# A change to a kernel

A Trainium2 kernel in raw Bass for eight cores. Each change is traced through the code before it is run; then its result is given, and at the end why.

## The inputs

From the reference program:

~~~python
kernel_name = 'mk_decoder_postln_d2_seqx_r8_d0ede3'
~~~

The reference program's inputs, by name, type and shape, before any split over the cores:

~~~text
x: float32 [16, 64, 512]
ctx_4096: float32 [16, 64, 512]
L0_attn_weight_qkv: float32 [6144, 512]
L0_attn_weight_proj: float32 [512, 4096]
L0_xattn_Wq: float32 [512, 512]
L0_xattn_bq: float32 [512]
L0_xattn_Wk: float32 [512, 512]
L0_xattn_bk: float32 [512]
L0_xattn_Wv: float32 [512, 512]
L0_xattn_bv: float32 [512]
L0_xattn_interference: float32 [16, 4, 4]
L0_xattn_amp: float32 [1]
L0_xattn_Wo: float32 [512, 512]
L0_xattn_bo: float32 [512]
L0_ffn_W_base: float32 [512, 512]
L0_ffn_b_base: float32 [512]
L0_ffn_W_router: float32 [8, 512]
L0_ffn_b_router: float32 [8]
L0_ffn_lora_A: float32 [8, 512, 16]
L0_ffn_lora_B: float32 [8, 16, 512]
L1_attn_Wq: float32 [4096, 512]
L1_attn_Wk: float32 [1024, 512]
L1_attn_Wv: float32 [1024, 512]
L1_attn_Wo: float32 [512, 4096]
L1_xattn_Wq: float32 [512, 512]
L1_xattn_bq: float32 [512]
L1_xattn_Wk: float32 [512, 128]
L1_xattn_bk: float32 [128]
L1_xattn_Wv: float32 [512, 128]
L1_xattn_bv: float32 [128]
L1_xattn_Wo: float32 [512, 512]
L1_xattn_bo: float32 [512]
L1_ffn_router_w: float32 [512, 16]
L1_ffn_router_b: float32 [16]
L1_ffn_router_bias: float32 [16]
L1_ffn_ew1: float32 [16, 512, 128]
L1_ffn_eb1: float32 [16, 128]
L1_ffn_ew2: float32 [16, 512, 128]
L1_ffn_eb2: float32 [16, 128]
L1_ffn_ew3: float32 [16, 128, 512]
L1_ffn_eb3: float32 [16, 512]
L1_ffn_sw1: float32 [512, 256]
L1_ffn_sb1: float32 [256]
L1_ffn_sw2: float32 [512, 256]
L1_ffn_sb2: float32 [256]
L1_ffn_sw3: float32 [256, 512]
L1_ffn_sb3: float32 [512]
~~~

## The kernel

This version passes the check below. Parts that the changes do not touch are left out, as marked.

~~~python
from contextlib import ExitStack
import numpy as np
import concourse.bass as bass
from concourse import mybir
F32 = mybir.dt.float32
F32R = mybir.dt.float32r
ALU = mybir.AluOpType
ACT = mybir.ActivationFunctionType
AX = mybir.AxisListType
CORES = 8
P = 128
SEQ_A, SEQ_B, DM = 16, 64, 512
BATCHES = SEQ_A // CORES
KC = DM // P
# ... lines 15 to 25 left out
BLOCK = 1024
# ... lines 27 to 30 left out
def wait(engine, semaphore, value):
    if value > 0:
        engine.wait_ge(semaphore, value)
def three_pass(pe, out, s_hi, s_lo, m_hi, m_lo, start, stop):
    pe.matmul(out, s_hi, m_hi, start=start, stop=False, skip_group_check=True)
    pe.matmul(out, s_hi, m_lo, start=False, stop=False, skip_group_check=True)
    return pe.matmul(out, s_lo, m_hi, start=False, stop=stop, skip_group_check=True)
# ... lines 38 to 41 left out
class WeightStream:
    def __init__(self, nc, ctx, flat):
        self.nc, self.flat = nc, flat
        self.raw = ctx.enter_context(nc.sbuf_tensor("w_raw", [P, RAW_SLOTS, BLOCK], F32))
        self.w_hi = ctx.enter_context(nc.sbuf_tensor("w_hi", [P, SPLIT_SLOTS, BLOCK], F32R))
        self.w_lo = ctx.enter_context(nc.sbuf_tensor("w_lo", [P, SPLIT_SLOTS, BLOCK], F32R))
# ... lines 48 to 50 left out
        self.widths, self.used_by, self.offset, self.split_at, self.split = [], [], [0], {}, []
        self.n_load = 0
    def block(self, width, used_by, split=False):
        n = len(self.widths)
        self.widths.append(width)
        self.used_by.append(used_by)
        self.offset.append(self.offset[-1] + P * width)
        if split:
            self.split_at[n] = len(self.split)
            self.split.append(n)
        return n
# ... lines 62 to 70 left out
    def arrived(self, engine, n):
        engine.wait_ge(self.loaded[n % RAW_SLOTS], 16 * (n // RAW_SLOTS + 1))
    def high(self, act, n):
        m, w = self.split_at[n], self.widths[n]
        self.arrived(act, n)
        if m >= SPLIT_SLOTS:
            act.wait_ge(*self.used_by[self.split[m - SPLIT_SLOTS]])
        self.nc.scalar.copy(self.w_hi[:, m % SPLIT_SLOTS, 0:w], self.raw[:, n % RAW_SLOTS, 0:w]).then_inc(self.hi_done, 1)
    def low(self, dve, n):
        m, w = self.split_at[n], self.widths[n]
        dve.wait_ge(self.hi_done, m + 1)
        dve.tensor_tensor(self.w_lo[:, m % SPLIT_SLOTS, 0:w], self.raw[:, n % RAW_SLOTS, 0:w],
                          self.w_hi[:, m % SPLIT_SLOTS, 0:w].bitcast(F32), ALU.subtract).then_inc(self.lo_done, 1)
    def ready(self, pe, n):
        if n in self.split_at:
            pe.wait_ge(self.lo_done, self.split_at[n] + 1)
        else:
            self.arrived(pe, n)
    def halves(self, n, start, stop):
        s = self.split_at[n] % SPLIT_SLOTS
        return self.w_hi[:, s, start:stop], self.w_lo[:, s, start:stop]
    def columns(self, n, start, stop):
        return self.raw[:, n % RAW_SLOTS, start:stop]
class Core:
    def __init__(self, nc, ctx, d):
        self.nc, self.d = nc, d
        sb = lambda name, shape, dt=F32: ctx.enter_context(nc.sbuf_tensor(name, shape, dt))
        self.stream = WeightStream(nc, ctx, d["weights"])
        self.x = sb("x", [P, DM])
        self.xT = sb("xT", [P, KC, P])
        self.ident = sb("ident", [P, P])
        self.ctx_raw = sb("ctx_raw", [P, KC, P])
        self.bank = ctx.enter_context(nc.psum_tensor("banks", [P, 8, 512], F32))
        self.sem = lambda name: nc.alloc_semaphore(name=name)
        self.norm_semaphores = [self.sem("norm_" + name) for name in Norm.NAMES]
        self.cross_semaphores = [self.sem("cross_" + name) for name in CrossAttention.NAMES]
        self.still = sb("still", [P, P])
        self.still_set = self.sem("still_set")
        self.eps = sb("eps", [P, 1])
        self.eps_set = self.sem("eps_set")
        self.ident_loaded = self.sem("ident_loaded")
        self.ctx_loaded = self.sem("ctx_loaded")
    def project(self, pe, out, blocks, n, start=True, stop=True, source=None, chunks=range(KC)):
        x = self.xT if source is None else source
        per_block = KC // len(blocks)
        for k in chunks:
            if k % per_block == 0:
                self.stream.ready(pe, blocks[k // per_block])
            col = k % per_block * n
            mm = pe.matmul(out, x[:, k, :], self.stream.columns(blocks[k // per_block], col, col + n),
                           start=start and k == 0, stop=stop and k == KC - 1, skip_group_check=True)
        return mm
    def busy(self, pe, b, n):
        for _ in range(n):
            pe.matmul(self.bank[:, b, 0:P], self.still[:], self.still[:], start=True, stop=True, skip_group_check=True)
    def residual(self, pe, out, start):
        return pe.matmul(out, self.ident[:], self.x[:], start=start, stop=False, skip_group_check=True)
class Norm:
    CHAIN = 6
    HALF = DM // 2
    NAMES = ("step", "dev_done", "normed", "turned", "x_front_done", "x_back_done")
    def __init__(self, core, ctx, name, i, out_bank, turn_banks, out_done):
        self.core, self.nc, self.i = core, core.nc, i
        sb = lambda n, shape: ctx.enter_context(core.nc.sbuf_tensor(f"{name}_{n}", shape, F32))
        self.stats, self.mv = sb("stats", [P, 6]), sb("mv", [P, 2])
        self.neg_half, self.dev, self.rstd, self.newton, self.unused = [sb(n, [P, 1]) for n in ("neg_half", "dev", "rstd", "newton", "unused")]
        self.step, self.dev_done, self.normed, self.turned, self.x_front_done, self.x_back_done = core.norm_semaphores
# ... lines 138 to 140 left out
    def rows(self, dve):
# ... lines 142 to 157 left out
        for h in range(2):
            half = slice(h * self.HALF, (h + 1) * self.HALF)
            nc.vector.tensor_scalar(x[:, half], self.out[:, half], self.mv[:, 0:1], self.rstd[:, 0:1],
                                    ALU.subtract, ALU.mult).then_inc(self.normed, 1)
    def root(self, act, after=None):
# ... lines 163 to 166 left out
    def halves(self, xT, h):
        return xT[:, h * KC // 2:(h + 1) * KC // 2, :].rearrange("p k n -> p (k n)")
# ... lines 169 to 175 left out
    def front(self, act):
        act.wait_ge(self.turned, 2 * self.i + 1)
        self.nc.scalar.copy(self.halves(self.core.xT, 0), self.turn_banks[0]).then_inc(self.x_front_done, 1)
    def back(self, dve):
        dve.wait_ge(self.turned, 2 * self.i + 2)
        self.nc.vector.tensor_copy(self.halves(self.core.xT, 1), self.turn_banks[1]).then_inc(self.x_back_done, 1)
    def ready(self, pe):
        pe.wait_ge(self.x_front_done, self.i + 1)
        pe.wait_ge(self.x_back_done, self.i + 1)
class Constants:
    def __init__(self, core, ctx, name, widths, rows={}):
        self.d = {n: core.d[f"{name}_{n}"] for n in widths}
        self.rows = rows
        self.tensors = {n: ctx.enter_context(core.nc.sbuf_tensor(f"{name}_{n}", [rows.get(n, P), w], F32)) for n, w in widths.items()}
        self.semaphore = core.sem(f"{name}_small_loaded")
        self.loaded = (self.semaphore, 16 * len(widths))
# ... lines 192 to 199 left out
class ColumnAttention:
    def __init__(self, core, ctx):
        self.core, self.nc = core, core.nc
        sb = lambda name, shape, dt=F32, where=ctx: where.enter_context(core.nc.sbuf_tensor(f"l0a_{name}", shape, dt))
        sem = lambda name: core.sem(f"l0a_{name}")
# ... lines 205 to 219 left out
        (self.xq_loaded, self.mask_loaded, self.keys_loaded, self.x_loaded, self.q_done, self.qT_hi_done, self.qT_lo_done, self.absorbed,
         self.qk_even_done, self.qk_odd_done, self.scores_done, self.masked, self.scores_turned, self.top_done, self.shifted, self.exp_done,
         self.total_done, self.inv_done, self.prob_ready, self.zeroed, self.prob_turned, self.pbd_front_done, self.pbd_back_done,
         self.u_front_done, self.u_back_done, self.o_done, self.o_hi_done, self.o_lo_done, self.out_done) = map(sem, names)
        self.averaged = {b: sem(f"averaged{b}") for b in (4, 5, 6, 7)}
        block = core.stream.block
        self.wq, self.wk = {}, {}
        for g in range(GROUPS):
            if g == 0:
                self.wq[g] = [block(DM, (self.q_done, 1)) for _ in range(KC)]
                continue
            first = block(BLOCK, (self.q_done, g + 1))
            if g % 2 == 1:
                self.wk[g // 2] = block(BLOCK, (self.absorbed, KC * (g + 1)), split=True)
            self.wq[g] = [first, block(BLOCK, (self.q_done, g + 1))]
        self.rows = [block(BLOCK, (self.averaged[5], 2 * (i + 1))) for i in range(JS // 2)]
        self.wv, self.wo = [], {}
        for g in range(GROUPS):
            if g % 2 == 0:
                self.wv.append(block(BLOCK, (self.o_done, g + 2)))
            if g > 0:
                self.wo[g - 1] = [block(BLOCK, (self.out_done, 2 * g - 1 + h), split=True) for h in range(2)]
        self.wo[GROUPS - 1] = [block(BLOCK, (self.out_done, 2 * GROUPS - 1 + h), split=True) for h in range(2)]
        self.last = (self.out_done, 2 * GROUPS)
    def sync(self, sp):
        core, d = self.core, self.core.d
        sp.dma_start(core.xT[:].rearrange("p k n -> p (k n)"), d["xqT"]).then_inc(self.xq_loaded, 16)
# ... lines 247 to 256 left out
    def tensor(self, pe):
        core, bank, stream = self.core, self.core.bank, self.core.stream
        def query(g):
            wait(pe, self.qT_lo_done, g - 1)
            per_block = KC // len(self.wq[g])
            for k in range(KC):
                n = self.wq[g][k // per_block]
                if k % per_block == 0:
                    stream.ready(pe, n)
                for h in range(QPG):
                    col = k % per_block * DM + h * HD
                    mm = pe.matmul(bank[:, g % 2, h * P:(h + 1) * P], stream.columns(n, col, col + HD), core.xT[:, k, :],
                                   start=k == 0 and h == 0, stop=k == KC - 1, skip_group_check=True)
            mm.then_inc(self.q_done, 1)
        def absorb(g):
            pe.wait_ge(self.qT_lo_done, g + 1)
            stream.ready(pe, self.wk[g // 2])
            for c in range(KC):
                wait(pe, (self.qk_even_done, self.qk_odd_done)[c % 2], 2 * (g - 1) + c // 2 + 1)
                col = g % 2 * DM + c * P
                w_hi, w_lo = stream.halves(self.wk[g // 2], col, col + P)
                three_pass(pe, bank[:, 4 + c, :], w_hi, w_lo, self.qT_hi[:, g % 2], self.qT_lo[:, g % 2], True, True).then_inc(self.absorbed, 1)
        def scores(q, j):
            wait(pe, self.masked, q - 1)
            for i in range(4):
                pair = QUARTER_PAIRS * q + 4 * j + i
                for c in range(KC):
                    mm = pe.matmul(bank[i * PAIR_KEYS:(i + 1) * PAIR_KEYS, q % 2, j * P:(j + 1) * P],
                                   self.xkT[:, c, pair * PAIR_KEYS:(pair + 1) * PAIR_KEYS],
                                   self.qk[:, c, 4 * pair:4 * pair + 4, :].rearrange("p t h -> p (t h)"),
                                   start=c == 0, stop=c == KC - 1, skip_group_check=True, tile_position=(0, i * PAIR_KEYS))
            if j == 1:
                mm.then_inc(self.scores_done, 1)
        def turn_scores(q):
# ... lines 291 to 293 left out
            wait(pe, self.shifted, q - 1)
# ... lines 295 to 303 left out
        def average(j):
            if j % 2 == 0:
                pe.wait_ge(self.pbd_front_done, j // 2 + 1)
                pe.wait_ge(self.pbd_back_done, j // 2 + 1)
                stream.ready(pe, self.rows[j // 2])
            for c in (2, 3, 0, 1):
                for r in range(2):
                    b, rows = 4 + 2 * (c // 2) + r, slice(64 * r, 64 * (r + 1))
                    if c % 2 == 0:
                        wait(pe, self.u_back_done if c == 2 else self.u_front_done, 2 * (j - 1) + r + 1)
                    col = j % 2 * DM + c * P
                    mm = pe.matmul(bank[:, b, c % 2 * 2 * P:(c % 2 + 1) * 2 * P], stream.columns(self.rows[j // 2], col, col + P)[rows],
                                   self.pbd[rows, j].rearrange("p i n -> p (i n)"), start=True, stop=True,
                                   skip_group_check=True, tile_position=(64 * r, 0))
                    if c % 2 == 1:
                        mm.then_inc(self.averaged[b], 1)
        def values(g):
            wait(pe, self.o_lo_done, g - 1)
            if g % 2 == 0:
                stream.ready(pe, self.wv[g // 2])
            for n, k in enumerate((2, 3, 0, 1)):
# ... lines 325 to 327 left out
                mm = pe.matmul(bank[:, g % 2, :], stream.columns(self.wv[g // 2], col, col + P),
                               self.u[:, k, QPG * g:QPG * (g + 1), :].rearrange("p h n -> p (h n)"),
                               start=n == 0, stop=n == KC - 1, skip_group_check=True)
            mm.then_inc(self.o_done, 1)
        def output(g):
            pe.wait_ge(self.o_lo_done, g + 1)
            for h in range(QPG):
                if h % 2 == 0:
                    stream.ready(pe, self.wo[g][h // 2])
                w_hi, w_lo = stream.halves(self.wo[g][h // 2], h % 2 * DM, (h % 2 + 1) * DM)
                mm = three_pass(pe, bank[:, 2, :], self.oT_hi[:, g % 2, h, :], self.oT_lo[:, g % 2, h, :], w_hi, w_lo,
# ... lines 339 to 390 left out
    def scalar(self, act):
        nc, bank, stream = self.nc, self.core.bank, self.core.stream
        def read_absorbed(g):
            for c in (1, 3):
                act.wait_ge(self.absorbed, KC * g + c + 1)
                nc.scalar.copy(*self.absorbed_keys(g, c)).then_inc(self.qk_odd_done, 1)
        for g in range(GROUPS):
            act.wait_ge(self.q_done, g + 1)
            wait(act, self.absorbed, KC * (g - 1))
            nc.scalar.copy(self.qT_hi[:, g % 2], bank[:, g % 2, :]).then_inc(self.qT_hi_done, 1)
# ... lines 401 to 408 left out
        def read_probs(q):
            act.wait_ge(self.prob_turned, q + 1)
            nc.scalar.copy(*self.diagonal(q, 0))
            nc.scalar.copy(*self.diagonal(q, 1)).then_inc(self.pbd_front_done, 1)
        def read_averages(j):
            for r in range(2):
                act.wait_ge(self.averaged[4 + r], j + 1)
                nc.scalar.copy(*self.averages(j, 0, r)).then_inc(self.u_front_done, 1)
# ... lines 417 to 429 left out
        for g in range(GROUPS):
            act.wait_ge(self.o_done, g + 1)
            wait(act, self.out_done, 2 * (g - 1))
            nc.scalar.copy(*self.by_row(self.oT_hi, g)).then_inc(self.o_hi_done, 1)
            for n in self.next_outputs(g):
                stream.high(act, n)
    def vector_queries(self, dve):
        nc, bank, stream = self.nc, self.core.bank, self.core.stream
# ... lines 438 to 442 left out
        for g in range(GROUPS):
            dve.wait_ge(self.qT_hi_done, g + 1)
            nc.vector.tensor_tensor(self.qT_lo[:, g % 2], bank[:, g % 2, :], self.qT_hi[:, g % 2].bitcast(F32),
                                    ALU.subtract).then_inc(self.qT_lo_done, 1)
# ... lines 447 to 451 left out
    def vector_softmax(self, dve):
        nc, bank = self.nc, self.core.bank
        def mask_scores(q):
            dve.wait_ge(self.scores_done, q + 1)
            wait(dve, self.scores_turned, q - 1)
            nc.vector.tensor_tensor(self.sT[:, q % 2], bank[:, q % 2, 0:2 * P].rearrange("p (j n) -> p j n", j=2),
                                    bcast(self.mask[:], 1, 2), ALU.add).then_inc(self.masked, 1)
        def shift(q):
# ... lines 460 to 463 left out
            nc.vector.tensor_tensor(self.prob[:, q], scores, bcast(self.top[:, q], 2, PAIR_KEYS), ALU.subtract).then_inc(self.shifted, 1)
# ... lines 465 to 501 left out
    def vector_values(self, dve):
        nc, stream = self.nc, self.core.stream
        for n in self.wo[0]:
            stream.low(dve, n)
        for g in range(GROUPS):
            dve.wait_ge(self.o_hi_done, g + 1)
            to, src = self.by_row(self.oT_lo, g)
            nc.vector.tensor_tensor(to, src, self.by_row(self.oT_hi, g)[0].bitcast(F32), ALU.subtract).then_inc(self.o_lo_done, 1)
# ... lines 510 to 518 left out
class CrossAttention:
# ... lines 520 to 524 left out
    def __init__(self, core, ctx, name, mixed, before, small, mix=None):
        self.core, self.nc, self.mixed, self.before, self.small, self.mix = core, core.nc, mixed, before, small, mix
# ... lines 527 to 532 left out
        sb = lambda n, shape, dt=F32: ctx.enter_context(core.nc.sbuf_tensor(f"{name}_{n}", shape, dt))
# ... lines 534 to 554 left out
        self.once, self.past, self.norm = (1, 0, 0) if mixed else (2, DM // 32 // 2, 3)
        block = core.stream.block
# ... lines 557 to 563 left out
    def project_keys(self, pe):
        core = self.core
        pe.wait_ge(core.ctx_loaded, 16)
        core.project(pe, core.bank[:, 0, :], self.wk, DM, source=core.ctx_raw).then_inc(self.k_done, 1)
    def project_values(self, pe, chunks=range(KC)):
        core, bank = self.core, self.core.bank
        mm = core.project(pe, bank[:, 1, 0:self.NV], self.wv, self.NV, source=core.ctx_raw, chunks=chunks)
# ... lines 571 to 576 left out
        bank = self.core.bank
# ... lines 578 to 583 left out
        bank = self.core.bank
# ... lines 585 to 592 left out
    def tensor(self, pe):
        core, bank = self.core, self.core.bank
        pP, pO = bank[:, 4, :], bank[:, 6, :].rearrange("p (c n) -> p c n", c=KC)
        def scores(w):
            wait(pe, self.shifted, self.past + w - 3)
            pe.wait_ge(self.q_ready, self.places + w // 2 + 1)
            for i in range(2):
                place, _, c = self.unit(w, i)
# ... lines 601 to 605 left out
        def turn_probs(w):
            pe.wait_ge(self.prob_ready, self.past + w + 1)
            wait(pe, self.probT_ready, self.past + w)
# ... lines 609 to 611 left out
        def attend(w):
# ... lines 613 to 615 left out
            for i in range(2):
                _, r, c = self.unit(w, i)
# ... lines 618 to 624 left out
        core.project(pe, bank[:, 2, :], self.wq, DM).then_inc(self.q_done, 1)
# ... lines 626 to 656 left out
        core.project(pe, bank[:, 7, :], self.wo, DM, start=False, source=self.oT).then_inc(self.out_done, 1)
    def scalar_keys_rows(self, act):
        nc, bank = self.nc, self.core.bank
        act.wait_ge(self.k_done, self.once)
        nc.scalar.copy(self.k_rows[:], bank[:, 0, :]).then_inc(self.k_read, 1)
    def scalar_value_rows(self, act):
        nc, bank = self.nc, self.core.bank
        if self.mixed:
            act.wait_ge(self.v_done, self.once)
            nc.scalar.copy(self.v_rows[:], bank[:, 1, :]).then_inc(self.v_read, 1)
    def scalar_keys(self, act):
        nc, bank, stream = self.nc, self.core.bank, self.core.stream
# ... lines 669 to 697 left out
    def scalar(self, act):
        nc, core, bank, stream = self.nc, self.core, self.core.bank, self.core.stream
        act.wait_ge(self.q_done, self.once)
        nc.scalar.copy(self.q_rows[:], bank[:, 2, :]).then_inc(self.q_read, 1)
        if self.mixed:
            self.scalar_keys(act)
            self.scalar_values(act)
        def read_probT(w):
            act.wait_ge(self.prob_turned, self.past + w + 1)
            wait(act, self.av_done, self.past + w - 1)
            nc.scalar.copy(self.probT[:, w % 2].rearrange("p i n -> p (i n)"), bank[:, 4, :]).then_inc(self.probT_ready, 1)
        def exponent(w):
            act.wait_ge(self.shifted, self.past + w + 1)
            nc.scalar.activation(self.prob[:, w % 4], self.prob[:, w % 4], ACT.Exp, scale=self.scale).then_inc(self.exp_done, 1)
        for w in range(3):
            exponent(w)
        for w in range(self.W):
            read_probT(w)
            if w + 3 < self.W:
                exponent(w + 3)
        act.wait_ge(self.av_done, self.past + self.W)
        nc.scalar.copy(self.oT[:].rearrange("p c n -> p (c n)"), bank[:, 6, :]).then_inc(self.o_done, 1)
    def vector_context(self, dve):
        nc, bank = self.nc, self.core.bank
# ... lines 722 to 728 left out
        nc, core = self.nc, self.core
# ... lines 730 to 741 left out
    def vector(self, dve):
        nc, core, bank = self.nc, self.core, self.core.bank
        dve.wait_ge(self.q_turned, self.once)
        self.add_bias(self.QT, 4, 2).then_inc(self.qT_done, 1)
        if self.mixed:
            dve.wait_ge(self.v_turned, self.once)
            self.add_bias(self.VT, 5, 1).then_inc(self.vT_done, 1)
            dve.wait_ge(self.q_mixed, self.once)
            queries = bank[:, 7, :].rearrange("p (c n) -> p c n", c=KC)
        else:
            dve.wait_ge(self.qT_done, self.once)
            queries = self.QT[:]
        for place in range(self.U):
            nc.vector.tensor_scalar(self.Qunit[:, :, place, :], queries, self.unit_mask[:, place:place + 1], None,
                                    ALU.mult).then_inc(self.q_ready, 1)
        def soften(ahead, behind):
            if ahead is not None:
                scores = bank[:, ahead % 4, :].rearrange("p (u k) -> p u k", u=8)
                dve.wait_ge(self.scores_done, self.past + ahead + 1)
                nc.vector.tensor_reduce(self.top[:, ahead % 4], scores, AX.X, ALU.max).then_inc(self.top_done, 1)
            if behind is not None:
                dve.wait_ge(self.exp_done, self.past + behind + 1)
                nc.vector.tensor_reduce(self.total[:, behind % 4], self.prob[:, behind % 4], AX.X, ALU.add).then_inc(self.total_done, 1)
            if ahead is not None:
                dve.wait_ge(self.top_done, self.past + ahead + 1)
                wait(dve, self.prob_turned, self.past + ahead - 3)
                nc.vector.tensor_tensor(self.prob[:, ahead % 4], scores, bcast(self.top[:, ahead % 4], 2, SB),
                                        ALU.subtract).then_inc(self.shifted, 1)
            if behind is not None:
                dve.wait_ge(self.total_done, self.past + behind + 1)
                wait(dve, self.prob_ready, self.past + behind - 3)
                nc.vector.reciprocal(self.inv[:, behind % 4], self.total[:, behind % 4]).then_inc(self.inv_done, 1)
        for w in range(self.W + 1):
            soften(w if w < self.W else None, w - 1 if w > 0 else None)
    def gpsimd(self, pool, norm_before):
        nc, core, stream = self.nc, self.core, self.core.stream
# ... lines 778 to 786 left out
class LowRankExperts:
    def __init__(self, core, ctx, name, before, small):
        self.core, self.nc, self.before, self.small = core, core.nc, before, small
        sb = lambda n, shape, dt=F32: ctx.enter_context(core.nc.sbuf_tensor(f"{name}_{n}", shape, dt))
        sem = lambda n: core.sem(f"{name}_{n}")
# ... lines 792 to 796 left out
        (self.x_biased, self.low_rank_done, self.step, self.hw_done, self.hw_turned, self.hwT_done,
         self.base_done, self.out_done) = map(sem, names)
        block = core.stream.block
# ... lines 800 to 803 left out
    def tensor(self, pe):
        core, bank, stream = self.core, self.core.bank, self.core.stream
        core.project(pe, bank[:, 0, 0:2 * P], self.w_low, 2 * P).then_inc(self.low_rank_done, 1)
        core.project(pe, bank[:, 7, :], self.w_base, DM, stop=False).then_inc(self.base_done, 1)
# ... lines 808 to 813 left out
        pe.matmul(bank[:, 7, :], self.hwT[:], stream.columns(self.w_up, 0, DM), start=False, stop=True,
                  skip_group_check=True).then_inc(self.out_done, 1)
    def scalar(self, act):
        nc, bank = self.nc, self.core.bank
        act.wait_ge(self.hw_turned, 1)
        nc.scalar.copy(self.hwT[:], bank[:, 1, 0:P]).then_inc(self.hwT_done, 1)
    def vector(self, dve):
        nc, bank = self.nc, self.core.bank
        def link(n, instruction):
            instruction.then_inc(self.step, 1)
            dve.wait_ge(self.step, n)
        dve.wait_ge(*self.small.loaded)
        dve.wait_ge(self.low_rank_done, 1)
        logits = bank[:, 0, P:2 * P].rearrange("p (e r) -> p e r", r=R0)[:, :, 0]
        link(1, nc.vector.tensor_tensor(self.z[:], logits, self.router_bias[:], ALU.add))
        link(2, nc.vector.max(self.top[:], self.z[:]))
        link(3, nc.vector.tensor_scalar(self.run[:, 0:1], self.top[:, 0:1], -1.0, None, ALU.add))
        for k in range(1, E0):
            link(k + 3, nc.vector.tensor_tensor(self.run[:, k:k + 1], self.run[:, k - 1:k], self.top[:, k:k + 1], ALU.add))
        link(E0 + 3, nc.vector.tensor_tensor(self.run[:], self.run[:], self.inv_k[:], ALU.mult))
        link(E0 + 4, nc.vector.tensor_reduce(self.tau[:], self.run[:], AX.X, ALU.max))
        link(E0 + 5, nc.vector.tensor_scalar(self.weight[:], self.z[:], self.tau[:, 0:1], 0.0, ALU.subtract, ALU.max))
        nc.vector.tensor_tensor(self.hw[:].rearrange("p (e r) -> p e r", r=R0), bank[:, 0, 0:P].rearrange("p (e r) -> p e r", r=R0),
                                bcast(self.weight[:], 2, R0), ALU.mult).then_inc(self.hw_done, 1)
    def gpsimd(self, pool, norm_before):
        nc, core = self.nc, self.core
# ... lines 840 to 842 left out
class RowAttention:
    NQK = (QPG + 1) * P
    def __init__(self, core, ctx, before, small):
        self.core, self.nc, self.before, self.small = core, core.nc, before, small
        sb = lambda name, shape, dt=F32: ctx.enter_context(core.nc.sbuf_tensor(f"l1a_{name}", shape, dt))
        sem = lambda name: core.sem(f"l1a_{name}")
# ... lines 849 to 858 left out
        (self.mask_rounded, self.proj_done, self.rope_read, self.rope_done, self.v_done, self.scores_done, self.top_done, self.shifted,
         self.exp_done, self.total_done, self.inv_done, self.prob_ready, self.prob_turned, self.probT_done, self.av_done,
         self.o_hi_done, self.o_lo_done, self.out_done) = map(sem, names)
        block = core.stream.block
# ... lines 863 to 873 left out
    def tensor(self, pe, cross):
        core, bank, stream = self.core, self.core.bank, self.core.stream
        def project(g):
            to, n = self.projected(g), self.NQK
            if g != 1:
                wait(pe, self.rope_read, g)
                wait(pe, self.v_done, g)
            for k in range(KC):
                if k % 2 == 0:
                    stream.ready(pe, self.wq[g][k // 2])
                for h in range(QPG):
                    col = k % 2 * DM + h * HD
                    pe.matmul(to[:, h * P:(h + 1) * P], stream.columns(self.wq[g][k // 2], col, col + HD), core.xT[:, k, :],
                              start=k == 0 and h == 0, stop=k == KC - 1, skip_group_check=True)
            stream.ready(pe, self.wkv[g])
            for k in range(KC):
                col = k * 2 * HD
                pe.matmul(to[:, n - P:n], stream.columns(self.wkv[g], col, col + HD), core.xT[:, k, :],
                          start=k == 0, stop=k == KC - 1, skip_group_check=True)
                mm = pe.matmul(to[:, n:n + HD], core.xT[:, k, :], stream.columns(self.wkv[g], col + HD, col + 2 * HD),
                               start=False, stop=k == KC - 1, skip_group_check=True)
            mm.then_inc(self.proj_done, 1)
        def scores(g):
            pe.wait_ge(self.rope_done, g + 1)
            wait(pe, self.shifted, g)
            pe.matmul(bank[:, 4, 0:QPG * SB].rearrange("p (h n) -> p h n", h=QPG), self.ident_r[:], bcast(self.mask_r[:], 1, QPG),
                      start=True, stop=False, skip_group_check=True)
            for h in range(QPG):
                for b in range(2):
                    mm = pe.matmul(bank[b * SB:(b + 1) * SB, 4, h * SB:(h + 1) * SB],
                                   self.qkT[:, g % 2, h * P + b * SB:h * P + (b + 1) * SB],
                                   self.qkT[:, g % 2, QPG * P + b * SB:QPG * P + (b + 1) * SB],
                                   start=False, stop=h == QPG - 1, skip_group_check=True)
            mm.then_inc(self.scores_done, 1)
        def turn_probs(g):
            pe.wait_ge(self.prob_ready, g + 1)
            wait(pe, self.probT_done, g)
# ... lines 911 to 914 left out
        def attend(g):
            pe.wait_ge(self.probT_done, g + 1)
            pe.wait_ge(self.v_done, max(g + 1, 2))
            wait(pe, self.o_lo_done, g)
            for b in range(2):
                for odd in range(2):
                    rows = slice(odd * SB, (odd + 1) * SB)
                    to = bank[:, 2 + odd, 0:2 * P].rearrange("p (j b n) -> p j b n", j=2, b=2)[:, :, b, :]
                    mm = pe.matmul(to, self.v[rows, g % 3, odd ^ b, :], self.probT[rows, g % 2, :, b * SB:(b + 1) * SB],
                                   start=b == 0, stop=True, skip_group_check=True, tile_position=(odd * SB, 0))
                    if b == 1:
                        mm.then_inc(self.av_done, 1)
        def output(g, halves=range(2)):
            pe.wait_ge(self.o_lo_done, g + 1)
            for half in halves:
                stream.ready(pe, self.wo[g][half])
                for h in (2 * half, 2 * half + 1):
                    w_hi, w_lo = stream.halves(self.wo[g][half], h % 2 * DM, (h % 2 + 1) * DM)
                    mm = three_pass(pe, bank[:, 7, :], self.oT_hi[:, g % 2, h, :], self.oT_lo[:, g % 2, h, :], w_hi, w_lo,
                                    False, g == GROUPS - 1 and h == QPG - 1)
                mm.then_inc(self.out_done, 1)
        project(0)
        project(1)
        pe.wait_ge(self.mask_rounded, 1)
        for g in range(GROUPS):
            scores(g)
            if g + 2 < GROUPS:
                project(g + 2)
# ... lines 943 to 961 left out
    def scalar(self, act, cross):
        nc, bank, stream = self.nc, self.core.bank, self.core.stream
        def read_v(g):
            act.wait_ge(self.rope_read, g + 1)
            wait(act, self.av_done, 2 * (g - 2))
            v = self.projected(g)[:, self.NQK:self.NQK + HD]
            nc.scalar.copy(self.v[:, g % 3, 0, :], v)
            nc.scalar.copy(self.v[0:SB, g % 3, 1, :], v[SB:P])
            nc.scalar.copy(self.v[SB:P, g % 3, 1, :], v[0:SB]).then_inc(self.v_done, 1)
        def read_attended(g):
            act.wait_ge(self.av_done, 2 * (g + 1))
            wait(act, self.out_done, 2 * (g - 1))
            nc.scalar.copy(*self.attended(self.oT_hi, g)).then_inc(self.o_hi_done, 1)
        act.wait_ge(*self.small.loaded)
        nc.scalar.copy(self.mask_r[:], self.small["mask"][:])
        nc.scalar.copy(self.ident_r[:], self.core.ident[:]).then_inc(self.mask_rounded, 1)
        read_v(0)
        read_v(1)
        for g in range(GROUPS):
            if g > 0:
                read_attended(g - 1)
            act.wait_ge(self.shifted, g + 1)
            nc.scalar.activation(self.prob[:, g % 2], self.prob[:, g % 2], ACT.Exp, scale=float(HD) ** -0.5).then_inc(self.exp_done, 1)
            for n in self.wo[g]:
                stream.high(act, n)
            if g == GROUPS - 2:
                cross.scalar_keys_rows(act)
            act.wait_ge(self.prob_turned, g + 1)
            wait(act, self.av_done, 2 * (g - 1))
            nc.scalar.copy(self.probT[:, g % 2].rearrange("p j n -> p (j n)"), bank[:, 5, 0:2 * P]).then_inc(self.probT_done, 1)
            if g + 2 < GROUPS:
                read_v(g + 2)
        read_attended(GROUPS - 1)
    def attended(self, oT, g):
        return oT[:, g % 2].rearrange("p (j o) n -> p o j n", o=2), self.core.bank[:, 2:4, 0:2 * P].rearrange("p o (j n) -> p o j n", j=2)
    def vector(self, dve, cross):
        nc, bank, stream = self.nc, self.core.bank, self.core.stream
        mid, times = HD // 2, 2 * (QPG + 1)
        def rope(g):
            dve.wait_ge(self.proj_done, g + 1)
            wait(dve, self.rope_done, g - 1)
            qk, cos, sin = [a.rearrange("p (h n) -> p h n", h=times) for a in
                            (self.projected(g)[:, 0:self.NQK], self.by_cos[:, g % 2], self.by_sin[:, g % 2])]
            nc.vector.tensor_tensor(cos, qk, bcast(self.cos[:], 1, times), ALU.mult)
            nc.vector.tensor_tensor(sin[0:mid], qk[mid:HD], bcast(self.sin[mid:HD], 1, times), ALU.mult)
            nc.vector.tensor_tensor(sin[mid:HD], qk[0:mid], bcast(self.sin[0:mid], 1, times), ALU.mult).then_inc(self.rope_read, 1)
        def low_attended(g):
            dve.wait_ge(self.o_hi_done, g + 1)
            to, src = self.attended(self.oT_lo, g)
            nc.vector.tensor_tensor(to, src, self.attended(self.oT_hi, g)[0].bitcast(F32), ALU.subtract).then_inc(self.o_lo_done, 1)
        dve.wait_ge(*self.small.loaded)
        rope(0)
        rope(1)
        for g in range(GROUPS):
            if g > 0:
                low_attended(g - 1)
            scores = bank[:, 4, 0:QPG * SB].rearrange("p (h n) -> p h n", h=QPG)
            dve.wait_ge(self.scores_done, g + 1)
            nc.vector.tensor_reduce(self.top[:, g % 2], scores, AX.X, ALU.max).then_inc(self.top_done, 1)
            dve.wait_ge(self.top_done, g + 1)
            wait(dve, self.prob_turned, g - 1)
            nc.vector.tensor_tensor(self.prob[:, g % 2], scores, bcast(self.top[:, g % 2], 2, SB), ALU.subtract).then_inc(self.shifted, 1)
            dve.wait_ge(self.exp_done, g + 1)
            nc.vector.tensor_reduce(self.total[:, g % 2], self.prob[:, g % 2], AX.X, ALU.add).then_inc(self.total_done, 1)
            dve.wait_ge(self.total_done, g + 1)
            wait(dve, self.prob_ready, g - 1)
            nc.vector.reciprocal(self.inv[:, g % 2], self.total[:, g % 2]).then_inc(self.inv_done, 1)
            for n in self.wo[g]:
                stream.low(dve, n)
            if g + 2 < GROUPS:
                rope(g + 2)
        low_attended(GROUPS - 1)
    def gpsimd(self, pool):
        nc = self.nc
        def rope_add(g):
            pool.wait_ge(self.rope_read, g + 1)
            wait(pool, self.scores_done, g - 1)
# ... lines 1039 to 1047 left out
class RoutedExperts:
    STEPS = 1 + E1 // QUAD
    def __init__(self, core, ctx, name, before, small):
        self.core, self.nc, self.before, self.small = core, core.nc, before, small
        sb = lambda n, shape, dt=F32: ctx.enter_context(core.nc.sbuf_tensor(f"{name}_{n}", shape, dt))
        sem = lambda n: core.sem(f"{name}_{n}")
        self.b1, self.b2, self.b3, self.sb3, self.r_bias, self.s_bias = [small[n] for n in ("b1", "b2", "b3", "sb3", "r_bias", "s_bias")]
        self.before_me = small["before"][:].rearrange("p (i j) -> p i j", i=E1)
        self.score, self.masked, self.rank, self.gate = [sb(n, [P, E1]) for n in ("score", "masked", "rank", "gate")]
        self.stat, self.gmax, self.keep = sb("stat", [P, 1]), sb("gmax", [P, G1]), sb("keep", [P, G1])
# ... lines 1058 to 1078 stand in the diff
        core, bank, stream = self.core, self.core.bank, self.core.stream
        def hidden(s):
            wait(pe, self.a1_done, s - 1)
            wait(pe, self.a2_done, s - 1)
# ... lines 1083 to 1105 stand in the diff
        hidden(1)
        turn_hidden(0)
        for s in range(self.STEPS):
            if s + 2 < self.STEPS:
                hidden(s + 2)
            if s + 1 < self.STEPS:
# ... lines 1112 to 1114 left out
                core.residual(pe, bank[:, 7, :], True)
                pe.wait_ge(self.step, self.GATE_STEPS)
                pe.transpose(bank[0:E1, 6, P:2 * P], self.gate[:], core.ident[:]).then_inc(self.gate_turned, 1)
            output(s)
            if s == 0:
# ... lines 1120 to 1135 stand in the diff
    def vector(self, dve):
        nc, bank = self.nc, self.core.bank
        taken = [0]
        def link(instruction):
            taken[0] += 1
            instruction.then_inc(self.step, 1)
            dve.wait_ge(self.step, taken[0])
        def ranks(values, m, out):
# ... lines 1144 to 1150 left out
        def biased(s):
            col, n = self.columns(s)
            h1, h2 = (bank[:, 0, 0:n], bank[:, 0, n:2 * n]) if s == 0 else (bank[:, s % 2, :], bank[:, 2 + s % 2, :])
            dve.wait_ge(self.h_done, 2 * s + 2)
            wait(dve, self.hid_done, s - 1)
            nc.vector.tensor_tensor(self.a1[:, s % 2, 0:n], h1, self.b1[:, col], ALU.add).then_inc(self.a1_done, 1)
            nc.vector.tensor_tensor(self.a2[:, s % 2, 0:n], h2, self.b2[:, col], ALU.add).then_inc(self.a2_done, 1)
        def product(s):
            dve.wait_ge(self.silu_done, s + 1)
            dve.wait_ge(self.a2_done, s + 1)
            wait(dve, self.h_turned, s - 1)
            if s == 0:
                nc.vector.tensor_tensor(self.hid[:, 0, 0:2 * P], self.a1[:, 0, 0:2 * P], self.a2[:, 0, 0:2 * P],
                                        ALU.mult).then_inc(self.hid_done, 1)
                return
            for e in range(QUAD):
                h, expert = slice(e * P, (e + 1) * P), QUAD * (s - 1) + e
                ins = nc.vector.scalar_tensor_tensor(out=self.hid[:, s % 2, h], in0=self.a1[:, s % 2, h],
# ... lines 1169 to 1176 stand in the diff
        link(nc.vector.tensor_reduce(self.stat[:], self.score[:], AX.X, ALU.max))
        link(nc.vector.tensor_scalar(self.score[:], self.score[:], self.stat[:, 0:1], None, ALU.subtract))
        dve.wait_ge(self.exp_done, 1)
        link(nc.vector.tensor_reduce(self.stat[:], self.score[:], AX.X, ALU.add))
# ... lines 1181 to 1187 left out
        link(nc.vector.tensor_tensor(grouped(self.masked), grouped(self.score), bcast(self.keep[:], 2, E1 // G1), ALU.mult))
        link(nc.vector.tensor_tensor(grouped(self.masked), grouped(self.masked), bcast(self.gmax[:], 2, E1 // G1), ALU.add))
        biased(0)
        product(0)
# ... lines 1192 to 1200 stand in the diff
        pool.wait_ge(*norm_before.rows_turned)
        nc.gpsimd.tensor_tensor(core.x[:], core.x[:], self.sb3[:], ALU.add).then_inc(self.x_biased, 1)
def build(nc, d, out):
    with ExitStack() as ctx:
        core = Core(nc, ctx, d)
# ... lines 1206 to 1227 left out
        norm_x1 = Norm(core, ctx, "norm_x1", 4, 7, (5, 6), cross1.last)
        with ExitStack() as c5:
            ffn1 = RoutedExperts(core, c5, "f1", cross1.last, small_f1)
        norm_f1 = Norm(core, ctx, "norm_f1", 5, 7, (2, 3), ffn1.last)
        stored = core.sem("stored")
        stream = core.stream
        with nc.Block() as block:
            @block.sync
            def _(sp):
# ... lines 1237 to 1250 left out
            @block.tensor
            def _(pe):
# ... lines 1253 to 1258 left out
                norm_a0.ready(pe)
# ... lines 1260 to 1263 left out
                norm_x0.ready(pe)
# ... lines 1265 to 1268 left out
                norm_f0.ready(pe)
# ... lines 1270 to 1273 left out
                norm_a1.ready(pe)
                cross1.tensor(pe)
                core.busy(pe, 0, 11)
                norm_x1.turn(pe)
                core.busy(pe, 0, 3)
                norm_x1.ready(pe)
                ffn1.tensor(pe)
            @block.scalar
            def _(act):
# ... lines 1283 to 1293 left out
                attn1.scalar(act, cross1)
                norm_a1.root(act, ACT.Exp)
                norm_a1.front(act)
                cross1.scalar_keys(act)
                cross1.scalar_values(act)
                cross1.scalar(act)
                norm_x1.root(act, ACT.Exp)
                norm_x1.front(act)
                ffn1.scalar(act)
                norm_f1.root(act)
            @block.vector
            def _(dve):
                attn0.vector_queries(dve)
                attn0.vector_softmax(dve)
                cross0.build_mix(dve)
                attn0.vector_values(dve)
                norm_a0.rows(dve)
# ... lines 1311 to 1318 left out
                attn1.vector(dve, cross1)
                cross1.vector_context(dve)
                norm_a1.rows(dve)
                norm_a1.back(dve)
                cross1.vector(dve)
                norm_x1.rows(dve)
                norm_x1.back(dve)
                ffn1.vector(dve)
                norm_f1.rows(dve)
            @block.gpsimd
            def _(pool):
                attn0.gpsimd(pool)
                cross0.gpsimd(pool, norm_a0)
                ffn0.gpsimd(pool, norm_x0)
                attn1.gpsimd(pool)
                cross1.gpsimd(pool, norm_a1)
                ffn1.gpsimd(pool, norm_x1)
# ... lines 1336 to 1338 left out
def _halves(w):
    w = _k_major(w)
    return [w[:, :BLOCK], w[:, BLOCK:]]
# ... lines 1342 to 1346 left out
def _weight_blocks(n):
    blocks = []
    w = n["L0_attn_weight_qkv"].reshape(GROUPS, QPG + 2, HD, DM)
    for g in range(GROUPS):
        if g == 0:
            blocks += np.split(w[g, 0:QPG].reshape(DM, DM).T, KC)
# ... lines 1353 to 1364 left out
def _later_blocks(n):
# ... lines 1366 to 1369 left out
    low, router = n[f + "lora_A"].transpose(1, 0, 2).reshape(DM, P), np.repeat(n[f + "W_router"].T, R0, axis=1)
    blocks.append(_k_major(side(low, router)))
# ... lines 1372 to 1399 left out
def _constants():
# ... lines 1401 to 1405 left out
    low, high = 1024 / 1.0, 1024 / 4.0
    scaled = np.where(wavelen > low, inv / 8.0, inv)
    smooth = (1024 / wavelen - 1.0) / (4.0 - 1.0)
    smoothed = (1.0 - smooth) / 8.0 * inv + smooth * inv
    freq = np.where((wavelen <= low) & (wavelen >= high), smoothed, scaled).astype(np.float32)
# ... lines 1411 to 1430 left out
def _lay_out(inputs):
# ... lines 1432 to 1436 left out
    for layer in range(2):
        o, to = f"L{layer}_xattn_", f"x{layer}_"
# ... lines 1439 to 1474 left out
~~~

## The check

Each version is built for the chip and then run in the instruction-level simulator with its race detector on. The run must end, and the outputs must be finite and agree with the reference within bounds. A version can fail by a data race, a semaphore race, a deadlock, NaN or inf, wrong values, a read of memory that it has not written, or a refusal by the build. The simulator fills memory that was never written with NaN and refuses most reads of bytes that still belong to an earlier tile.

## Change 1, to the kernel above

~~~diff
--- before.py
+++ after.py
@@ -1058,21 +1058,25 @@
         self.cmp, self.same = sb("cmp", [P, E1, E1]), sb("same", [P, E1, E1])
         self.gateT = sb("gateT", [E1, P])
         self.a1, self.a2, self.hid = [sb(n, [P, 2, DM]) for n in ("a1", "a2", "hid")]
-        self.hT = sb("hT", [P, 2, DM])
+        self.xT_hi, self.xT_lo = [sb(n, [P, KC, P], F32R) for n in ("xT_hi", "xT_lo")]
+        self.hT_hi, self.hT_lo = [sb(n, [P, 2, DM], F32R) for n in ("hT_hi", "hT_lo")]
         names = ("x_biased", "r_done", "step", "exp_done", "gate_turned", "gateT_read", "h_done", "a1_done", "a2_done",
-                 "silu_done", "hid_done", "h_turned", "hT_done", "y_done")
+                 "silu_done", "hid_done", "h_turned", "hT_hi_done", "hT_lo_done", "y_done", "x_hi_done", "x_lo_done")
         (self.x_biased, self.r_done, self.step, self.exp_done, self.gate_turned, self.gateT_read, self.h_done,
-         self.a1_done, self.a2_done, self.silu_done, self.hid_done, self.h_turned, self.hT_done, self.y_done) = map(sem, names)
+         self.a1_done, self.a2_done, self.silu_done, self.hid_done, self.h_turned, self.hT_hi_done, self.hT_lo_done, self.y_done, self.x_hi_done, self.x_lo_done) = map(sem, names)
         block = core.stream.block
         self.wr = [block(KC * P, (self.r_done, 1))]
         self.w12, self.w3 = {}, {}
         for s in range(self.STEPS + 2):
             if s < self.STEPS:
-                self.w12[s] = [block(BLOCK, (self.h_done, 2 * s + 1 + (i // 2 if s else 1))) for i in range(2 if s == 0 else 4)]
+                self.w12[s] = [block(BLOCK, (self.h_done, 2 * s + 1 + (i // 2 if s else 1)), split=s >= 2 and i < 2)
+                               for i in range(2 if s == 0 else 4)]
             if s >= 2:
-                self.w3[s - 2] = [block(BLOCK, (self.y_done, s - 1)) for _ in range(1 if s == 2 else 2)]
+                self.w3[s - 2] = [block(BLOCK, (self.y_done, s - 1), split=True) for _ in range(1 if s == 2 else 2)]
         self.last = (self.y_done, self.STEPS)
         self.GATE_STEPS = 22
+    def split_behind(self, s):
+        return (self.w12[s + 2][0:2] if s + 2 < self.STEPS else []) + self.w3[s]
     def columns(self, s):
         return (slice(0, 2 * P), 2 * P) if s == 0 else (slice(2 * P + (s - 1) * DM, 2 * P + s * DM), DM)
     def tensor(self, pe):
@@ -1083,23 +1087,32 @@
             if s == 0:
                 core.project(pe, bank[:, 0, :], self.w12[0], DM).then_inc(self.h_done, 2)
             else:
-                core.project(pe, bank[:, s % 2, :], self.w12[s][0:2], DM).then_inc(self.h_done, 1)
+                if s == 1:
+                    core.project(pe, bank[:, 1, :], self.w12[1][0:2], DM).then_inc(self.h_done, 1)
+                else:
+                    pe.wait_ge(self.x_lo_done, 1)
+                    for k in range(KC):
+                        if k % 2 == 0:
+                            stream.ready(pe, self.w12[s][k // 2])
+                        mm = three_pass(pe, bank[:, s % 2, :], self.xT_hi[:, k, :], self.xT_lo[:, k, :],
+                                        *stream.halves(self.w12[s][k // 2], k % 2 * DM, (k % 2 + 1) * DM), k == 0, k == KC - 1)
+                    mm.then_inc(self.h_done, 1)
                 core.project(pe, bank[:, 2 + s % 2, :], self.w12[s][2:4], DM).then_inc(self.h_done, 1)
         def turn_hidden(s):
             pe.wait_ge(self.hid_done, s + 1)
-            wait(pe, self.hT_done, s - 1)
+            wait(pe, self.hT_lo_done, s - 1)
             for e in range(self.columns(s)[1] // P):
                 mm = pe.transpose(bank[:, 4 + s % 2, e * P:(e + 1) * P], self.hid[:, s % 2, e * P:(e + 1) * P], core.ident[:])
             mm.then_inc(self.h_turned, 1)
         def output(s):
-            pe.wait_ge(self.hT_done, s + 1)
+            pe.wait_ge(self.hT_lo_done, s + 1)
             n = self.columns(s)[1] // P
             for e in range(n):
                 if e % 2 == 0:
                     stream.ready(pe, self.w3[s][e // 2])
-                mm = pe.matmul(bank[:, 7, :], self.hT[:, s % 2, e * P:(e + 1) * P],
-                               stream.columns(self.w3[s][e // 2], e % 2 * DM, (e % 2 + 1) * DM),
-                               start=False, stop=s == self.STEPS - 1 and e == n - 1, skip_group_check=True)
+                hT = [a[:, s % 2, e * P:(e + 1) * P] for a in (self.hT_hi, self.hT_lo)]
+                mm = three_pass(pe, bank[:, 7, :], *hT, *stream.halves(self.w3[s][e // 2], e % 2 * DM, (e % 2 + 1) * DM),
+                                False, s == self.STEPS - 1 and e == n - 1)
             mm.then_inc(self.y_done, 1)
         core.project(pe, bank[:, 6, 0:P], self.wr, P).then_inc(self.r_done, 1)
         hidden(0)
@@ -1120,16 +1133,19 @@
                 pe.wait_ge(self.gateT_read, 1)
                 pe.matmul(bank[:, 7, :], self.gateT[:], self.b3[:], start=False, stop=False, skip_group_check=True)
     def scalar(self, act):
-        nc, bank = self.nc, self.core.bank
+        nc, bank, stream = self.nc, self.core.bank, self.core.stream
+        nc.scalar.copy(self.xT_hi[:], self.core.xT[:]).then_inc(self.x_hi_done, 1)
         act.wait_ge(self.step, 3)
         nc.scalar.activation(self.score[:], self.score[:], ACT.Exp).then_inc(self.exp_done, 1)
         for s in range(self.STEPS):
             n = self.columns(s)[1]
             act.wait_ge(self.a1_done, s + 1)
             nc.scalar.activation(self.a1[:, s % 2, 0:n], self.a1[:, s % 2, 0:n], ACT.Silu).then_inc(self.silu_done, 1)
+            for block in self.split_behind(s):
+                stream.high(act, block)
             act.wait_ge(self.h_turned, s + 1)
             wait(act, self.y_done, s - 1)
-            nc.scalar.copy(self.hT[:, s % 2, 0:n], bank[:, 4 + s % 2, 0:n]).then_inc(self.hT_done, 1)
+            nc.scalar.copy(self.hT_hi[:, s % 2, 0:n], bank[:, 4 + s % 2, 0:n]).then_inc(self.hT_hi_done, 1)
             if s == 1:
                 act.wait_ge(self.gate_turned, 1)
                 nc.scalar.copy(self.gateT[:], bank[0:E1, 6, P:2 * P]).then_inc(self.gateT_read, 1)
@@ -1169,8 +1185,17 @@
                                                      scalar=self.gate[:, expert:expert + 1], in1=self.a2[:, s % 2, h],
                                                      op0=ALU.mult, op1=ALU.mult)
             ins.then_inc(self.hid_done, 1)
+        def low_hidden(s):
+            n = self.columns(s)[1]
+            for block in self.split_behind(s):
+                self.core.stream.low(dve, block)
+            dve.wait_ge(self.hT_hi_done, s + 1)
+            nc.vector.tensor_tensor(self.hT_lo[:, s % 2, 0:n], bank[:, 4 + s % 2, 0:n], self.hT_hi[:, s % 2, 0:n].bitcast(F32),
+                                    ALU.subtract).then_inc(self.hT_lo_done, 1)
         grouped = lambda a: a[:].rearrange("p (g i) -> p g i", g=G1)
         dve.wait_ge(*self.small.loaded)
+        dve.wait_ge(self.x_hi_done, 1)
+        nc.vector.tensor_tensor(self.xT_lo[:], self.core.xT[:], self.xT_hi[:].bitcast(F32), ALU.subtract).then_inc(self.x_lo_done, 1)
         dve.wait_ge(self.r_done, 1)
         logits = bank[:, 6, 0:P].rearrange("p (e r) -> p e r", r=P // E1)[:, :, 0]
         link(nc.vector.tensor_tensor(self.score[:], logits, self.r_bias[:], ALU.add))
@@ -1192,9 +1217,11 @@
         ranks(self.masked[:], E1, self.rank[:])
         link(nc.vector.scalar_tensor_tensor(out=self.gate[:], in0=self.rank[:], scalar=1.5, in1=self.score[:],
                                             op0=ALU.is_lt, op1=ALU.mult))
+        low_hidden(0)
         for s in range(1, self.STEPS):
             biased(s)
             product(s)
+            low_hidden(s)
     def gpsimd(self, pool, norm_before):
         nc, core = self.nc, self.core
         pool.wait_ge(*self.small.loaded)
~~~

### Trace

1. The hunks in order, without judgement.
   - `__init__` tensors: `hT` [P,2,DM] F32 is replaced by `xT_hi`, `xT_lo` [P,KC,P] F32R and `hT_hi`, `hT_lo` [P,2,DM] F32R.
   - `__init__` semaphores: `hT_done` becomes `hT_hi_done` and `hT_lo_done`; `x_hi_done` and `x_lo_done` are added.
   - `__init__` blocks: `w12[s][0:2]` for s >= 2 and all `w3` blocks gain `split=True`. `split_behind(s)` is new.
   - PE `hidden(s)`: for s >= 2 the first projection becomes `three_pass` into bank s % 2.
   - PE `turn_hidden` and `output`: waits move to `hT_lo_done`, and `output` uses `three_pass` into bank 7.
   - ACT `scalar`: a new first instruction copies `core.xT` into `xT_hi`. `stream.high` calls are added per s, and the PSUM copy now writes `hT_hi`.
   - DVE `vector`: `low_hidden` is new, `xT_lo` is written at the start, and `low_hidden(0)` and `low_hidden(s)` are called.

2. Names. The list `names` has 8+2+6 = 16 entries: x_biased, r_done, step, exp_done, gate_turned, gateT_read, h_done, a1_done, a2_done, silu_done, hid_done, h_turned, hT_hi_done, hT_lo_done, y_done, x_hi_done, x_lo_done. Counting these singly gives 17, so the figure 16 is wrong. The unpacking has x_biased to h_done (7), a1_done to h_turned (5), then hT_hi_done, hT_lo_done, y_done, x_hi_done, x_lo_done (5), also 17 and in the same order. The names match.

3. Space. Per partition, `hT` was 2*512*4 = 4096 B. The new tensors take 2*(4*128*4) + 2*4096 = 12288 B, a growth of 8192 B. The slot counts of the stream are in left-out lines, so no total can be formed.

4. Split order. `low` waits `hi_done` for `m + 1`, so ACT must issue `high` in creation order. In the loop, s=2 creates w12[2] (two split blocks) then w3[0] (one); s=3 creates w12[3][0:2] then w3[1] (two). `split_behind(0)` is w12[2][0:2] + w3[0], and `split_behind(1)` is w12[3][0:2] + w3[1]. In the last two trips only w3 remains on both sides. ACT and DVE both follow this list, so the counts agree.

5. Can the split slots form a cycle? ACT at s=0 issues `silu_done` 1, then `high` for three blocks, then waits `h_turned` 1. PE runs hidden(0), hidden(1), turn_hidden(0), hidden(2). Is turn_hidden(0) held by anything later? It needs `hid_done` 1 from product(0), which needs only `silu_done` 1 and `a2_done` 1, before any `high`. hidden(2) needs the lows of w12[2], issued in `low_hidden(0)` before its `hT_hi_done` wait. DVE reaches it after the gate steps, which need PE's router projection only.
   At s=1, ACT signals silu 2 before `high` on w12[3] and w3[1]. If a slot reuse there waits on `h_done` 5 or `y_done` 1, PE supplies these in trip 0: hidden(2), the left-out turn lines, output(0). output(0) needs `hT_lo_done` 1, already produced by DVE in low_hidden(0). The next transposition needs `hid_done` 2 from product(1), which needs silu 2, issued earlier. No cycle appears in a middle trip such as s=2 either: slots freed by trip s-1 are on PE ahead of what trip s needs. The exact slot counts are left out.

6. PSUM banks 4 and 5. ACT reads `bank[:, 4 + s % 2]` and signals `hT_hi_done` s+1; DVE waits for s+1 before reading the same bank. PE's next transposition into that bank waits `hT_lo_done` s-1, meaning step s-2 was read by both. For s=2 that is count 1. The three engines are kept in turn. `hT_hi` slot s % 2 is rewritten after `y_done` s-1, and `hT_lo` follows `hT_hi_done` s+1, which inherits that wait.

7. Operands. `hT_hi`, `xT_hi` and `w_hi` are all F32R, written by ACT copies, with the high half read as F32 through `bitcast` in the DVE subtractions. That is the form the stream's own `high` and `low` use on the same two engines, and both operands of the subtraction start at partition 0.

8. The new reads of `core.xT`: who writes those bytes? `norm_x1.front(act)` writes chunks 0 and 1 on ACT:
   `self.nc.scalar.copy(self.halves(self.core.xT, 0), self.turn_banks[0]).then_inc(self.x_front_done, 1)`.
   `norm_x1.back(dve)` writes chunks 2 and 3 on DVE:
   `self.nc.vector.tensor_copy(self.halves(self.core.xT, 1), self.turn_banks[1]).then_inc(self.x_back_done, 1)`.
   With KC = 4, `halves(xT, 1)` is `xT[:, 2:4, :]`, bytes 1024 to 2047 of each partition.

9. Does ACT wait for the back half? In `build`, `norm_x1.front(act)` is followed directly by `ffn1.scalar(act)`, whose first instruction is
   `nc.scalar.copy(self.xT_hi[:], self.core.xT[:]).then_inc(self.x_hi_done, 1)`.
   It reads all 2048 bytes. The last ACT wait before it is in `front`: `act.wait_ge(self.turned, 2 * self.i + 1)`, with i = 4 a wait for 9. `back` waits for 10, a later transposition. So when ACT passes 9, the count 10 may not exist, and DVE's copy may not have started. The waits on `x_back_done` are in `ready(pe)`, and PE orders itself only. The next ACT wait, `act.wait_ge(self.step, 3)`, stands after the copy. Nothing orders DVE's write of chunks 2 and 3 with ACT's read. The Trainium skill states in its architecture page that engines run in parallel and synchronize only through semaphores, so this pair is unordered.

10. Could another chain close it? ACT's earlier waits concern cross1 and the norm's root, all before the transposition `back` consumes. DVE's `back` waits only `turned`, signalled by PE. No chain runs from `back` to the copy. The front half is a write followed by a read on ACT with no wait either; the skill's semaphore remarks warn about such pairs on VectorE, but the back half already decides.

11. DVE's `xT_lo`: it waits `x_hi_done` 1, which follows ACT's front copy, and chunks 2 and 3 are DVE's own earlier write. PE waits `x_lo_done` before its reads of both tensors, and `x_lo_done` follows `x_hi_done`.

12. Weighing. The slot, bank and semaphore counts hold where printed, and no deadlock shows. The unordered pair of step 9 stands in fully printed lines: ACT reads `xT[:, 2:4]` while DVE writes it. A race detector should meet it at the start of the last feed-forward stage, before wrong values could be compared. A refusal for space stays possible but cannot be formed. The forecast is a data race on `xT`.

Verdict before the run: it fails with a data race (chance of passing: 4 in 100).

### Result

The version failed with a data race.

~~~text
RaceCondition: Single-core race (core 0)
READ(xT) without proper synchronization with prior op WRITE(xT) which is Activation instruction #208, but this READ is only synchronized with Activation instructions through #206.
Prior Instruction I-2765 : ACT TensorCopy wait:S[norm_turned]>=9 out=[dt.float32@xT_set:[[512, 128], [1, 256]]] in=[dt.float32@banks_set+2560:[[4096, 128], [1, 256]]]  update:S[norm_x_front_done]++1
Current Instruction I-2766 : ACT TensorCopy out=[dt.float32r@f1_xT_hi_set:[[512, 128], [1, 512]]] in=[dt.float32@xT_set:[[512, 128], [1, 512]]]  update:S[f1_x_hi_done]++1
~~~

## Trying a fix

Step 10 noted this pair: I-2765, Activation #208, is the front copy behind `norm_turned` 9; I-2766 reads it into `f1_xT_hi_set`, synchronized only through #206. Step 9 found the unordered back half. `norm_x1.ready(act)` supplies both waits, for 5, and orders DVE's `xT_lo` through `x_hi_done`.

~~~diff
--- before.py
+++ after.py
@@ -1327,4 +1327,5 @@
                 norm_x1.root(act, ACT.Exp)
                 norm_x1.front(act)
+                norm_x1.ready(act)
                 ffn1.scalar(act)
                 norm_f1.root(act)
~~~

ACT now waits for `x_front_done` 5 and `x_back_done` 5 before it reads `xT`, so both writers have finished. Neither count depends on `ffn1`, so no cycle arises, and no space is added. Slot counts, the bank handover and the split order held in the trace. What remains is a second fault in the split stream or in reused space, which rests on left-out lines; a pass is likely. Chance of passing: 88 in 100.

The patched version passed the check.

The pass confirms that the added waits close the reported pair and bring no deadlock; the patched version was not run on a chip. The patch cures the fault and keeps the whole change. Both waits are needed: the front copy and the back copy signal different semaphores, and neither count implies the other. The patch takes away only the copy's freedom to start before both halves are written, which was the fault itself. The forecast's "Slot counts [...] held in the trace" is false: step 5 says "The exact slot counts are left out".

## Why change 1 failed

The deciding rule, from the message, is that queue order on ACT does not order a read after the write of those bytes; a wait on the writer's semaphore does. Before the change, in the printed lines, only PE read this `xT`, after `norm_x1.ready(pe)`.

A chip could read stale values: the Trainium skill's architecture page calls unsynced concurrent access to one memory a real hazard, which covers the DVE half. For the ACT pair, the VectorE page reports stale same-engine reads on DVE and for a ScalarE accumulator output.

The trace in hindsight. The outcome was reached through another pair than the one reported. Steps 8 and 9 picked the right read, but chose DVE's write. Step 10 saw the reported pair, "no wait either", and then passed over it with "the back half already decides".

Step 11 is false where it closes the read of `xT_lo` with "chunks 2 and 3 are DVE's own earlier write": ownership gives no order. In the patched version `x_hi_done` follows ACT's wait on `x_back_done`, so DVE's existing wait on `x_hi_done` supplies the order. Step 5 is also false where it says that the gate steps "need PE's router projection only": DVE also waits `exp_done` 1 there, which ACT gives once `step` reaches 3; this closes no cycle. The trace's counts, 17 names (after its own correction of 16), 8192 B growth and wait 9, recount correctly.

The pass of the patched version settles two doubts that rested on left-out lines: the build accepted the space of step 3, and the slot cycle of step 5 did not occur in the simulator.

To carry over. When a new instruction reads a tensor that its own engine wrote earlier, check that a wait or an explicit drain orders it after that write, the wait either on the writer's semaphore or on a count that itself follows the write's completion. Check for such a wait for each part that another engine writes.
